# A change to a kernel

A Trainium2 kernel in Tile for eight cores. Each change is traced through the code before it is run; then its result is given, and at the end why.

## The inputs

From the reference program:

~~~python
kernel_name = 'mk_vit_tower_d1_tok_img768_r4_924ded'
~~~

The reference program's inputs, by name, type and shape, before any split over the cores:

~~~text
x: bfloat16 [8, 3, 128, 128]
L0_tok_gamma: bfloat16 [3840]
L0_tok_beta: bfloat16 [3840]
L0_tok_W: bfloat16 [3840, 192]
L0_tok_b: bfloat16 [192]
L0_attn_W_in: bfloat16 [902, 192]
L0_attn_conv_w: bfloat16 [512, 1, 4]
L0_attn_conv_b: bfloat16 [512]
L0_attn_dt_bias: bfloat16 [6]
L0_attn_A_log: bfloat16 [6]
L0_attn_D_param: bfloat16 [6]
L0_attn_norm_w: bfloat16 [384]
L0_attn_W_out: bfloat16 [192, 384]
L0_ffn_Ws: bfloat16 [192, 9]
L0_ffn_bs: bfloat16 [9]
L0_ffn_W1: bfloat16 [9, 192, 768]
L0_ffn_b1: bfloat16 [9, 768]
L0_ffn_W2: bfloat16 [9, 768, 192]
L0_ffn_b2: bfloat16 [9, 192]
~~~

## The kernel

This version passes the check below.

~~~python
from concourse import mybir, bass
import contextlib
F32 = mybir.dt.float32
BF = mybir.dt.bfloat16
U32 = mybir.dt.uint32
AF = mybir.ActivationFunctionType
OP = mybir.AluOpType
AX = mybir.AxisListType
ET = mybir.EngineType
def input_shard_spec():
    return {"x": (("core_a", "core_b", "hbm"), None, None, None)}
def bc(ap, axis, n):
    a = ap.unsqueeze(axis)
    shape = list(a.shape)
    shape[axis] = n
    return a.broadcast_to(shape)
def kernel(tc, ins, outs):
    nc = tc.nc
    ins = {k: v[tuple([slice(None)] * len(v.shape))] for k, v in ins.items()}
    x = ins["x"]
    out = outs[0][:, :, :]
    EPS = 1e-5
    es = contextlib.ExitStack()
    with es:
        cp = es.enter_context(tc.sbuf_pool(name="const", bufs=1))
        wk = es.enter_context(tc.sbuf_pool(name="work", bufs=1))
        ps = es.enter_context(tc.psum_pool(name="ps", bufs=1))
        es.enter_context(tc.manual_schedule(engines={ET.PE, ET.Activation, ET.SP, ET.DVE, ET.Pool}))
        mm, act, dve, pool, sp_q = nc.tensor.matmul, nc.scalar, nc.vector, nc.gpsimd, nc.sync
        def sb(shape, dt, name, p=wk):
            return p.tile(shape, dt, name=name)
        def zero(eng, ap2d):
            eng.memset(ap2d.bitcast(U32), 0)
        pa = ps.tile([128, 512], F32, name="pa")
        pb = ps.tile([128, 512], F32, name="pb")
        pc = ps.tile([128, 512], F32, name="pc")
        pd = ps.tile([128, 512], F32, name="pd")
        px_pool = contextlib.ExitStack()
        pxp = px_pool.enter_context(tc.psum_pool(name="pxp", bufs=1))
        pX = pxp.tile([128, 4, 2, 256], F32, name="pX")
        Xa = sb([128, 3, 3, 128], BF, "Xa")
        Xb = sb([128, 2, 3, 128], BF, "Xb")
        Wz = sb([128, 3, 192], BF, "Wz", cp)
        Wx = sb([128, 4, 192], BF, "Wx", cp)
        cwr = sb([128, 2048], BF, "cwr", cp)
        cwB = sb([128, 4, 512], BF, "cwB", cp)
        WxT0 = sb([128, 512], BF, "WxT0", cp)
        WxT1 = sb([64, 512], BF, "WxT1", cp)
        Wt = sb([128, 30, 192], BF, "Wt", cp)
        gb = sb([128, 2, 30], BF, "gb", cp)
        Wo = sb([128, 384], BF, "Wo", cp)
        Wo2 = sb([64, 384], BF, "Wo2", cp)
        w1a = sb([128, 9, 768], BF, "w1a", cp)
        w1b = sb([65, 9, 768], BF, "w1b", cp)
        w2 = sb([128, 9, 6, 192], BF, "w2", cp)
        Wdt = sb([6, 192], BF, "Wdt", cp)
        trow = sb([66, 192], BF, "trow", cp)
        WcT0 = sb([128, 4, 512], BF, "WcT0", cp)
        WcT1 = sb([65, 4, 512], BF, "WcT1", cp)
        WzT0 = sb([128, 384], BF, "WzT0", cp)
        WzT1 = sb([65, 384], BF, "WzT1", cp)
        WdtT0 = sb([128, 6], BF, "WdtT0", cp)
        WdtT1 = sb([65, 6], BF, "WdtT1", cp)
        Alog = sb([128, 6], BF, "Alog", cp)
        Dp = sb([128, 6], BF, "Dp", cp)
        nw = sb([128, 384], BF, "nw", cp)
        Ws0 = sb([128, 9], BF, "Ws0", cp)
        Ws1 = sb([65, 9], BF, "Ws1", cp)
        b2 = sb([9, 192], BF, "b2", cp)
        Win = ins["L0_attn_W_in"]
        W1, W2 = ins["L0_ffn_W1"], ins["L0_ffn_W2"]
        KC = [0, 6, 12, 18, 23, 27, 30]
        def tokrows(t, width, c0, cn):
            return bass.AP(t.tensor, t.offset + c0, [[30 * width, 8], [240 * width, 16], [1, cn]])
        xh = x[0].rearrange("c h w -> h c w")
        zz = sb([128, 512], BF, "zz", cp)
        ones = sb([128, 128], BF, "ones", cp)
        zero(dve, zz[:])
        dve.memset(ones[:], 1.0)
        zero(dve, Xb[0:1, 0].rearrange("p c w -> p (c w)"))
        zero(dve, Xb[96:128, 1].rearrange("p c w -> p (c w)"))
        dve.memset(Xa[:, 1, :, 0:1], 0.0)
        dve.memset(Xa[:, 2, :, 127:128], 0.0)
        sp_q.dma_start(out=Xa[:, 0], in_=xh)
        act.dma_start(out=cwr[0:128:32, :], in_=ins["L0_attn_conv_w"].rearrange("c o k -> o (c k)").broadcast_to([4, 2048]))
        act.dma_start(out=Xb[1:128, 0], in_=xh[0:127])
        sp_q.dma_start(out=Xb[0:127, 1], in_=xh[1:128])
        for i in range(6):
            if i == 1:
                sp_q.dma_start(out=Wx[:], in_=Win[384:896, :].rearrange("(p j) m -> p j m", j=4))
            sp_q.dma_start(out=Wt[:, KC[i]:KC[i + 1], :], in_=tokrows(ins["L0_tok_W"], 192, KC[i] * 192, (KC[i + 1] - KC[i]) * 192))
        sp_q.dma_start(out=Wz[:], in_=Win[0:384, :].rearrange("(p j) m -> p j m", j=3))
        sp_q.dma_start(out=Wo[:], in_=ins["L0_attn_W_out"][0:128, :])
        sp_q.dma_start(out=Wo2[:], in_=ins["L0_attn_W_out"][128:192, :])
        for e0 in range(0, 9, 3):
            sp_q.dma_start(out=w1a[:, e0:e0 + 3, :], in_=W1[e0:e0 + 3, 0:128, :].rearrange("e d f -> d e f"))
            sp_q.dma_start(out=w1b[0:64, e0:e0 + 3, :], in_=W1[e0:e0 + 3, 128:192, :].rearrange("e d f -> d e f"))
            if e0 == 0:
                sp_q.dma_start(out=Ws0[:], in_=ins["L0_ffn_Ws"][0:128, :])
                sp_q.dma_start(out=Ws1[0:64, :], in_=ins["L0_ffn_Ws"][128:192, :])
                sp_q.dma_start(out=Ws1[64:65, :], in_=ins["L0_ffn_bs"].unsqueeze(0))
                sp_q.dma_start(out=b2[:], in_=ins["L0_ffn_b2"])
                sp_q.dma_start(out=w1b[64:65, :, :], in_=ins["L0_ffn_b1"].unsqueeze(0))
        for e in range(9):
            sp_q.dma_start(out=w2[:, e].rearrange("p (a i) d -> p a (i d)", i=2), in_=W2[e].rearrange("(a p i) d -> p a (i d)", a=3, i=2))
        act.preload_act_table_set("natural_log_exp_and_others")
        dve.memset(trow[64:66, :], 0.0)
        Xq = sb([128, 3, 128], BF, "Xq")
        def asel(o, i, pattern, base, cm, cmp, fill=0.0):
            pool.affine_select(out=o, in_=i, pattern=pattern, base=base, channel_multiplier=cm, compare_op=cmp, fill=fill)
        def warm(n, N=512, o=None):
            for _ in range(n):
                mm((pc if o is None else o)[:, 0:N], lhsT=zz[:, 0:128], rhs=zz[:, 0:N], start=True, stop=True)
        warm(4)
        warm(1, 256)
        def taps(k, o):
            mm(o[:], lhsT=ones[32 * k:32 * k + 1, :], rhs=cwr[32 * k:32 * k + 1, k:2048:4], start=True, stop=True, tile_position=(32 * k, 0))
        for k, o in enumerate([pa, pb, pc, pd]):
            taps(k, o)
        for k, o in [(1, pb), (2, pc), (3, pd)]:
            act.copy(cwB[:, k], o[:])
        xG = sb([128, 30, 64], BF, "xG")
        ident = sb([128, 128], BF, "ident", cp)
        onef = sb([128, 8], F32, "onef", cp)
        mk = sb([128, 2, 8], F32, "mk", cp)
        mkb = sb([128, 2, 8], BF, "mkb", cp)
        mt = sb([128, 2, 8], F32, "mt", cp)
        own = mk[:, 1]
        pool.memset(onef[:], 1.0)
        asel(ident[:], ones[:], [[-1, 128]], 0, 1, OP.is_equal)
        pool.dma_start(out=gb[:, 0], in_=tokrows(ins["L0_tok_gamma"], 1, 0, 30))
        asel(own, onef[:], [[-16, 8]], 0, 1, OP.is_ge)
        asel(own, own, [[16, 8]], 15, -1, OP.is_ge)
        asel(mt[:, 0], onef[:], [[-16, 8]], 1, 1, OP.is_ge)
        asel(mt[:, 0], mt[:, 0], [[16, 8]], 14, -1, OP.is_ge)
        asel(mt[:, 1], onef[:], [[-16, 8]], -1, 1, OP.is_ge)
        asel(mt[:, 1], mt[:, 1], [[16, 8]], 16, -1, OP.is_ge)
        pool.dma_start(out=gb[:, 1], in_=tokrows(ins["L0_tok_beta"], 1, 0, 30))
        pool.memset(xG[:].bitcast(U32)[:, :, 1:32], 0)
        pool.dma_start(out=Wdt[:], in_=Win[896:902, :])
        pool.dma_start(out=trow[65:66, :], in_=ins["L0_tok_b"].unsqueeze(0))
        pool.dma_start(out=WdtT1[64:65, :], in_=ins["L0_attn_dt_bias"].unsqueeze(0))
        pool.dma_start(out=WcT1[64:65, :, :], in_=bc(ins["L0_attn_conv_b"].unsqueeze(0), 1, 4))
        pool.dma_start(out=Alog[:], in_=ins["L0_attn_A_log"].partition_broadcast(128))
        pool.dma_start(out=nw[:], in_=ins["L0_attn_norm_w"].partition_broadcast(128))
        pool.dma_start(out=Dp[:], in_=ins["L0_attn_D_param"].partition_broadcast(128))
        uT0 = sb([128, 67], BF, "uT0")
        uT1 = sb([65, 67], BF, "uT1")
        vT0 = sb([128, 64], BF, "vT0")
        vT1 = sb([65, 64], BF, "vT1")
        pool.memset(uT0[:, 0:3], 0.0)
        pool.memset(uT1[0:64, 0:3], 0.0)
        pool.memset(uT1[64:65, :], 0.25)
        zero(pool, WzT1[64:65, :])
        pool.memset(vT1[64:65, :], 1.0)
        J = sb([128, 32], BF, "J", cp)
        T = sb([128, 2, 240], BF, "T", cp)
        zero(dve, T[:].rearrange("p a m -> p (a m)"))
        onec = sb([128, 1], F32, "onec", cp)
        epst = sb([64, 1], F32, "epst", cp)
        st = sb([64, 2], BF, "st")
        xT = sb([128, 30, 64], BF, "xT")
        dve.memset(onec[:], 1.0)
        dve.memset(epst[:], EPS)
        dve.tensor_tensor(J[:], ident[:, 0:32], ident[:, 32:64], OP.add)
        dve.tensor_tensor(J[:], J[:], ident[:, 64:96], OP.add)
        dve.tensor_tensor(T[:, :, 112:128], J[:].rearrange("p (a h) -> p a h", a=2), ident[:, 96:128].rearrange("p (a h) -> p a h", a=2), OP.add)
        dve.tensor_copy(Xa[:, 1, :, 1:128], Xa[:, 0, :, 0:127])
        dve.tensor_copy(Xa[:, 2, :, 0:127], Xa[:, 0, :, 1:128])
        dve.tensor_tensor(Xq[:], Xa[:, 0], Xa[:, 0], OP.mult)
        dve.tensor_tensor(mkb[:, 1], mt[:, 0], mt[:, 1], OP.add)
        dve.tensor_copy(mkb[:, 0], own)
        dve.tensor_tensor(mk[:, 0], own, mkb[:, 1], OP.add)
        dve.tensor_copy(cwB[:, 0], pa[:])
        def patch(X, c0, n, a):
            ps0 = X[:].ap[0][0]
            for i in range(2):
                for c in range(4):
                    for g in range(4):
                        bb = X[32 * g:32 * g + 32, 0, 0, 0:1]
                        mov = bass.AP(bb.tensor, bb.offset + 4 * c + 2 * i, [[ps0, 32], [128, n], [1, 2], [16, 8]])
                        mm(pX[32 * c:32 * c + 32, g, a, c0 * 16:(c0 + n) * 16], lhsT=T[32 * g:32 * g + 32, a, 112 - 16 * i:144 - 16 * i], rhs=mov, start=(i == 0), stop=(i == 1), tile_position=(32 * g, 32 * c))
        pS = pa[:, 0:32].rearrange("p (d f t) -> p d f t", d=2, f=2)
        Lk = sb([128, 2, 2, 8, 8], F32, "Lk")
        patch(Xa, 0, 9, 0)
        patch(Xa, 0, 9, 1)
        for d, src in enumerate([Xa[:, 0], Xq[:]]):
            for c in range(3):
                mm(pS[:, d].rearrange("p f t -> p (f t)"), lhsT=src[:, c, :], rhs=mkb[:].rearrange("p f t -> p (f t)"), start=(c == 0), stop=(c == 2))
        for d in range(2):
            dve.tensor_tensor(Lk[:, d], bc(pS[:, d], 3, 8), bc(mk[:], 2, 8), OP.mult)
        patch(Xb, 9, 6, 0)
        patch(Xb, 9, 6, 1)
        act.copy(xG[:, :, 0:2], gb[:].rearrange("p t k -> p k t"))
        e2 = sb([64, 1], F32, "e2")
        nmu = sb([64, 1], F32, "nmu")
        nvar = sb([64, 1], F32, "nvar")
        lnv = sb([64, 1], F32, "lnv")
        rstd0 = sb([64, 1], F32, "rstd0")
        ev0 = sb([64, 1], F32, "ev0")
        pXv = pX[:].rearrange("p g a c -> p (g a) c")[:, :, 0:240].rearrange("p r (k b w) -> p b k r w", b=2, w=8)
        P = pa[0:64, 256:448]
        def evac(k0, k1):
            if k0 < 15 < k1:
                evac(k0, 15)
                evac(15, k1)
                return
            b = k0 // 15
            o = xT[:, k0:k1, 0:64].rearrange("p k (r w) -> p k r w", w=8)
            dve.tensor_tensor(o, pXv[:, b, k0 - b * 15:k1 - b * 15], bc(bc(gb[:, 0, k0:k1], 2, 8), 3, 8), OP.mult)
        def gm(k):
            mm(pb[64:128, 0:192], lhsT=xG[:, k, :], rhs=Wt[:, k, :], start=(k == 0), stop=(k == 29))
        def pmm(c):
            for k in range(KC[c], KC[c + 1]):
                if k + 3 < 30:
                    gm(k + 3)
                mm(P, lhsT=xT[:, k, 0:64], rhs=Wt[:, k, :], start=(k == 0), stop=False)
        pst = pc[:, 128:160].bitcast(BF)
        stT = sb([66, 64], BF, "stT")
        gbw = sb([66, 192], BF, "gbw")
        pxt0 = pd[:, 0:256].bitcast(BF)
        pxt1 = pd[0:64, 256:512].bitcast(BF)
        for j in range(4):
            nc.tensor.transpose(pxt0[:, j * 128:(j + 1) * 128], Wx[:, j, 0:128], ident[:])
        for j in range(4):
            nc.tensor.transpose(pxt1[:, j * 128:(j + 1) * 128], Wx[:, j, 128:192], ident[:])
        for k in range(3):
            gm(k)
        act.copy(WxT1[:].rearrange("m (p j) -> m j p", j=4), pxt1.rearrange("m (j p) -> m j p", j=4))
        evac(0, 3)
        evac(3, KC[1])
        pool.tensor_tensor(WcT1[0:64, 0:3], bc(WxT1[:], 1, 3), cwB[0:64, 0:3], OP.mult)
        U = sb([128, 64], BF, "U", cp)
        Ls = sb([128, 64], BF, "Ls", cp)
        expA = sb([128, 3], F32, "expA")
        UA = sb([128, 3, 64], F32, "UA", cp)
        DI = sb([128, 3, 64], BF, "DI", cp)
        for r in range(2):
            hf = slice(r * 64, r * 64 + 64)
            asel(U[hf], ones[hf, 0:64], [[1, 64]], 0, -1, OP.is_ge)
            asel(Ls[hf], ones[hf, 0:64], [[-1, 64]], 0, 1, OP.is_gt)
        evac(KC[1], KC[2])
        evac(KC[2], KC[3])
        pmm(0)
        for d in range(2):
            for f in range(2):
                mm(pc[0:64, d:d + 1], lhsT=Lk[:, d, f].rearrange("p a b -> p (a b)"), rhs=onec[:], start=(f == 0), stop=(f == 1))
        pmm(1)
        pmm(2)
        dve.tensor_scalar(nmu[:], pc[0:64, 0:1], -1.0 / 3840, None, OP.mult)
        dve.tensor_scalar(e2[:], pc[0:64, 1:2], 1.0 / 3840, EPS, OP.mult, OP.add)
        dve.tensor_scalar(st[:, 0:1], pc[0:64, 0:1], -1.0 / 3840, None, OP.mult)
        dve.scalar_tensor_tensor(nvar[:], nmu[:], nmu[:], e2[:], OP.mult, OP.subtract)
        act.copy(WxT0[:].rearrange("m (p j) -> m j p", j=4), pxt0.rearrange("m (j p) -> m j p", j=4))
        act.activation(lnv[:], nvar[:], AF.Ln, scale=-1.0)
        act.activation(st[:, 1:2], lnv[:], AF.Exp, scale=0.5)
        act.activation(rstd0[:], lnv[:], AF.Exp, scale=-0.5)
        evac(KC[3], KC[4])
        evac(KC[4], KC[5])
        evac(KC[5], KC[6])
        pmm(3)
        nc.tensor.transpose(pst[64:66, :], st[:], ident[0:64, 0:64], tile_position=(0, 64))
        for r in range(2):
            hf = slice(r * 64, r * 64 + 64)
            act.activation(expA[hf], Alog[hf, r:6:2], AF.Exp)
        pool.tensor_scalar(WdtT1[64:65, :], WdtT1[64:65, :], 4.0, None, OP.mult)
        pool.tensor_scalar(expA[:], expA[:], -1.0, None, OP.mult)
        pool.tensor_tensor(UA[:], bc(expA[:], 2, 64), bc(U[:], 1, 3), OP.mult)
        dve.tensor_scalar(ev0[:], nvar[:], -EPS, None, OP.mult)
        dve.tensor_tensor(WcT0[:, 0:2], bc(WxT0[:], 1, 2), cwB[:, 0:2], OP.mult)
        dve.tensor_copy(stT[64:66, :], pst[64:66, :])
        for r in range(2):
            hf = slice(r * 64, r * 64 + 64)
            asel(DI[hf], bc(Dp[hf, r:6:2], 2, 64), [[0, 3], [-1, 64]], 0, 1, OP.is_equal)
        pool.tensor_tensor(Wo[:], Wo[:], nw[:], OP.mult)
        pool.tensor_tensor(Wo2[:], Wo2[:], nw[0:64, :], OP.mult)
        pmm(4)
        pmm(5)
        dve.tensor_tensor(gbw[64:66, :], pb[64:66, 0:192], trow[64:66, :], OP.add)
        dve.tensor_tensor(WcT0[:, 2], WxT0[:], cwB[:, 2], OP.mult)
        pzt0 = pd[:, 0:192].bitcast(BF)
        pzt1 = pc[0:64, 256:448].bitcast(BF)
        for j in range(3):
            nc.tensor.transpose(pzt1[:, j * 128:(j + 1) * 128], Wz[:, j, 128:192], ident[:])
        mm(P, lhsT=stT[64:66, :], rhs=gbw[64:66, :], start=False, stop=True)
        px_pool.close()
        ps2 = es.enter_context(tc.psum_pool(name="ps2", bufs=1))
        put = ps2.tile([128, 512], F32, name="put")
        junk = ps2.tile([128, 512], F32, name="junk")
        pe_ = ps2.tile([128, 512], F32, name="pe_")
        pf_ = ps2.tile([128, 512], F32, name="pf_")
        halves = [slice(0, 64), slice(64, 128)]
        bn = sb([64, 6], F32, "bn")
        mv = sb([64, 2], F32, "mv")
        l1 = sb([64, 1], F32, "l1")
        r1 = sb([64, 1], F32, "r1")
        u = sb([64, 192], BF, "u")
        dr1 = sb([64, 64], BF, "dr1")
        h0 = sb([64, 192], F32, "h0")
        dve.bn_stats(bn[:], P)
        dve.bn_aggr(mv[:], bn[:])
        for j in range(3):
            nc.tensor.transpose(pzt0[:, j * 128:(j + 1) * 128], Wz[:, j, 0:128], ident[:])
        pwd = pd[:, 256:288].bitcast(BF)
        nc.tensor.transpose(pwd[:, 0:6], Wdt[:, 0:128], ident[0:6, 0:6])
        nc.tensor.transpose(pwd[0:64, 8:14], Wdt[:, 128:192], ident[0:6, 0:6])
        warm(3, 512, pe_)
        act.copy(WzT1[0:64, :].rearrange("m (p j) -> m j p", j=3), pzt1.rearrange("m (j p) -> m j p", j=3))
        act.activation(l1[:], mv[:, 1:2], AF.Ln, bias=ev0[:])
        act.activation(r1[:], l1[:], AF.Exp, scale=-0.5)
        dve.tensor_scalar(u[:], P, mv[:, 0:1], None, OP.subtract)
        dve.tensor_copy(WdtT0[:], pwd[:, 0:6])
        dve.tensor_copy(WdtT1[0:64, :], pwd[0:64, 8:14])
        dve.tensor_scalar(dr1[:], ident[0:64, 0:64], r1[:], None, OP.mult)
        mm(put[:, 0:64], lhsT=u[:, 0:128], rhs=dr1[:], start=True, stop=True)
        mm(junk[0:64, 64:128], lhsT=u[:, 128:192], rhs=dr1[:], start=True, stop=True)
        warm(1, 512, pe_)
        act.copy(uT0[:, 3:67], put[:, 0:64])
        act.copy(uT1[0:64, 3:67], junk[0:64, 64:128])
        dve.tensor_tensor(WcT0[:, 3], WxT0[:], cwB[:, 3], OP.mult)
        dve.tensor_tensor(WcT1[0:64, 3], WxT1[:], cwB[0:64, 3], OP.mult)
        act.copy(WzT0[:].rearrange("m (p j) -> m j p", j=3), pzt0.rearrange("m (j p) -> m j p", j=3))
        U0 = uT0[:, 3:67]
        U1 = uT1[:, 3:67]
        pdt = put[:, 64:67]
        pBC = pf_[:, 0:64]
        px = pc[:, 0:192]
        pz = pb[:, 256:448]
        pseg = junk[:, 128:320]
        pG = pf_[:, 128:192]
        def pairs(o, terms, first=True, last=True):
            for i, (l, w) in enumerate(terms):
                for r in range(2):
                    mm(o[halves[r]], lhsT=l, rhs=w(r), start=(first and i == 0), stop=(last and i == len(terms) - 1))
        pairs(pdt, [(U0, lambda r: WdtT0[:, r:6:2]), (U1, lambda r: WdtT1[:, r:6:2])])
        def xw(k, wc):
            return lambda r: wc[:, k, 0:384].rearrange("p (h two c) -> p two h c", two=2, c=64)[:, r]
        for k in range(4):
            mm(pBC, lhsT=WcT0[:, k, 384:512], rhs=uT0[:, k:k + 64], start=(k == 0), stop=False)
        for k in range(4):
            mm(pBC, lhsT=WcT1[:, k, 384:512], rhs=uT1[:, k:k + 64], start=False, stop=(k == 3))
        for j in range(3):
            mm(pb[:, 256 + j * 64:320 + j * 64], lhsT=WzT0[:, j * 128:(j + 1) * 128], rhs=U0, start=True, stop=False)
            mm(pb[:, 256 + j * 64:320 + j * 64], lhsT=WzT1[:, j * 128:(j + 1) * 128], rhs=U1, start=False, stop=True)
        pairs(px, [(uT0[:, k:k + 64], xw(k, WcT0)) for k in range(4)], last=False)
        pairs(px, [(uT1[:, k:k + 64], xw(k, WcT1)) for k in range(4)], first=False)
        dta = sb([128, 3], F32, "dta")
        dte = sb([128, 3], F32, "dte")
        dtl = sb([128, 3], F32, "dtl")
        dt = sb([128, 3], F32, "dt")
        rA = sb([128, 3, 64], BF, "rA")
        Udt = sb([128, 3, 64], F32, "Udt")
        def sig(src, n, name):
            e = sb([128, n], F32, name)
            dve.tensor_scalar(e[:], src, -1.0, 60.0, OP.mult, OP.min)
            return e
        def ex(e):
            act.activation(e[:], e[:], AF.Exp)
        def ln1(e):
            act.activation(e[:], e[:], AF.Ln, bias=1.0)
        def exn(e):
            act.activation(e[:], e[:], AF.Exp, scale=-1.0)
        E = sb([128, 3, 64], BF, "E")
        WoT = sb([128, 3, 192], BF, "WoT", cp)
        BC = sb([64, 2, 64], BF, "BC")
        xs = sb([128, 3, 64], BF, "xs")
        Gu = sb([128, 3, 64], BF, "Gu")
        M = sb([128, 3, 64], BF, "M")
        sz = sb([128, 192], BF, "sz")
        act.activation(dta[:], pdt, AF.Abs)
        act.activation(dte[:], dta[:], AF.Exp, scale=-1.0)
        act.activation(dtl[:], dte[:], AF.Ln, bias=1.0)
        sBC = sig(pBC, 64, "sBC")
        szg = sig(pz, 192, "szg")
        dve.scalar_tensor_tensor(dt[:], pdt, 0.0, dtl[:], OP.max, OP.add)
        ex(sBC)
        dve.tensor_tensor(rA[:], bc(dt[:], 2, 64), UA[:], OP.mult)
        pool.tensor_tensor(Udt[:], bc(dt[:], 2, 64), bc(U[:], 1, 3), OP.mult)
        m0 = sb([64, 1], F32, "m0")
        v0e = sb([64, 1], F32, "v0e")
        r0q = sb([64, 1], F32, "r0q")
        pool.tensor_tensor(m0[:], mv[:, 0:1], rstd0[:], OP.mult)
        pool.tensor_tensor(r0q[:], rstd0[:], rstd0[:], OP.mult)
        pool.tensor_tensor(v0e[:], mv[:, 1:2], r0q[:], OP.mult)
        pool.tensor_scalar(v0e[:], v0e[:], EPS, None, OP.add)
        hTs = [sb([128, 448], BF, f"hT{i}") for i in range(5)]
        for t in hTs:
            pool.memset(t[:, 384:448], 0.0)
        I2 = sb([128, 64], BF, "I2", cp)
        for r in range(2):
            pool.tensor_copy(I2[r * 64:r * 64 + 64, :], ident[r * 64:r * 64 + 64, r * 64:r * 64 + 64])
        iota9 = sb([128, 9], F32, "iota9", cp)
        pool.iota(iota9[:], [[1, 9]], base=0, channel_multiplier=0, allow_small_or_imprecise_dtypes=True)
        for r in range(2):
            mm(pseg[halves[r]], lhsT=Ls[halves[r]], rhs=rA[halves[r]].rearrange("p h l -> p (h l)"), start=True, stop=True)
        ln1(sBC)
        sx = sig(px, 192, "sx")
        ex(szg)
        exn(sBC)
        ln1(szg)
        ex(sx)
        act.activation(E[:].rearrange("p h l -> p (h l)"), pseg, AF.Exp)
        ln1(sx)
        dve.tensor_tensor(BC[:, 0], sBC[0:64, :], pBC[0:64], OP.mult)
        dve.tensor_tensor(BC[:, 1], sBC[64:128, :], pBC[64:128], OP.mult)
        for r in range(2):
            mm(pG[halves[r]], lhsT=BC[:, 0], rhs=BC[:, 1], start=True, stop=True)
        pot = pd[:].bitcast(BF)
        for j in range(3):
            nc.tensor.transpose(pot[:, j * 192:j * 192 + 128], Wo[:, j * 128:(j + 1) * 128], ident[:])
        for j in range(3):
            nc.tensor.transpose(pot[:, j * 192 + 128:j * 192 + 192], Wo2[:, j * 128:(j + 1) * 128], ident[0:64, 0:64])
        warm(2, 512, pe_)
        exn(sx)
        exn(szg)
        act.copy(WoT[:], pot[:, 0:576].rearrange("p (j d) -> p j d", j=3))
        act.activation(h0[:], P, AF.Copy, scale=rstd0[:])
        dve.tensor_tensor(Gu[:], bc(pG, 1, 3), Udt[:], OP.mult)
        dve.tensor_tensor(M[:], E[:], Gu[:], OP.mult)
        dve.tensor_tensor(xs[:].rearrange("p h c -> p (h c)"), sx[:], px, OP.mult)
        dve.tensor_tensor(sz[:], szg[:], pz, OP.mult)
        h0c = sb([64, 192], F32, "h0c")
        pool.tensor_scalar(h0c[:], h0[:], m0[:], None, OP.subtract)
        py = pf_[:, 256:448]
        for j in range(3):
            for i, w in enumerate([DI, M]):
                for r in range(2):
                    mm(pf_[halves[r], 256 + j * 64:320 + j * 64], lhsT=xs[halves[r], j, :], rhs=w[halves[r], j, :], start=(i == 0), stop=(i == 1))
        warm(1, 512, pe_)
        gT = sb([128, 3, 64], BF, "gT")
        sq = sb([128, 3, 64], BF, "sq")
        vq = sb([64, 1], F32, "vq")
        rq = sb([64, 1], F32, "rq")
        h1 = sb([64, 192], F32, "h1")
        pO = pe_[0:64, 0:192]
        pq = pa[0:64, 0:1]
        dve.tensor_tensor(gT[:].rearrange("p j t -> p (j t)"), py, sz[:], OP.mult)
        dve.tensor_tensor(sq[:], gT[:], gT[:], OP.mult)
        for j in range(3):
            mm(pO, lhsT=gT[:, j, :], rhs=WoT[:, j, :], start=(j == 0), stop=(j == 2))
        for j in range(3):
            mm(pq, lhsT=sq[:, j, :], rhs=ones[:, 0:1], start=(j == 0), stop=(j == 2))
        bnO = sb([64, 6], F32, "bnO")
        mvO = sb([64, 2], F32, "mvO")
        hO = sb([64, 192], F32, "hO")
        cO = sb([64, 1], F32, "cO")
        c2 = sb([64, 1], F32, "c2")
        ve2 = sb([64, 1], F32, "ve2")
        r2 = sb([64, 1], F32, "r2")
        v = sb([64, 192], BF, "v")
        dr2 = sb([64, 64], BF, "dr2")
        Oc = sb([64, 192], F32, "Oc")
        act.activation(vq[:], pq, AF.Ln, scale=1.0 / 384, bias=epst[:])
        act.activation(rq[:], vq[:], AF.Exp, scale=-0.5)
        dve.bn_stats(bnO[:], pO)
        dve.scalar_tensor_tensor(hO[:], pO, 2.0 / 192, h0c[:], OP.mult, OP.mult, accum_out=cO[:])
        dve.bn_aggr(mvO[:], bnO[:])
        dve.scalar_tensor_tensor(c2[:], mvO[:, 1:2], rq[:], cO[:], OP.mult, OP.add)
        dve.tensor_scalar(Oc[:], pO, mvO[:, 0:1], None, OP.subtract)
        act.activation(ve2[:], c2[:], AF.Ln, scale=rq[:], bias=v0e[:])
        act.activation(r2[:], ve2[:], AF.Exp, scale=-0.5)
        act.preload_act_table_set("gelu_and_others")
        dve.scalar_tensor_tensor(v[:], Oc[:], rq[:], h0c[:], OP.mult, OP.add)
        dve.tensor_scalar(dr2[:], ident[0:64, 0:64], r2[:], None, OP.mult)
        warm(6, 512, pd)
        mm(put[:, 0:64], lhsT=v[:, 0:128], rhs=dr2[:], start=True, stop=True)
        mm(junk[0:64, 0:64], lhsT=v[:, 128:192], rhs=dr2[:], start=True, stop=True)
        dve.tensor_copy(vT0[:], put[:, 0:64])
        dve.tensor_copy(vT1[0:64, :], junk[0:64, 0:64])
        dve.scalar_tensor_tensor(h1[:], pO, rq[:], h0[:], OP.mult, OP.add)
        phs = [pc, pd, pe_, pf_]
        def hid(j):
            return slice((j // 2) * 256 + j % 2, (j // 2) * 256 + 256, 2)
        def w1mm(e):
            ph = phs[e % 4]
            for j in range(6):
                mm(ph[:, j * 64:(j + 1) * 64], lhsT=w1a[:, e, hid(j)], rhs=vT0[:], start=True, stop=False)
                mm(ph[:, j * 64:(j + 1) * 64], lhsT=w1b[:, e, hid(j)], rhs=vT1[:], start=False, stop=True)
        def gelu(e):
            act.activation(hTs[e % 5][:, 0:384], phs[e % 4][:, 0:384], AF.Gelu)
        lg = sb([128, 9], F32, "lg")
        m8 = sb([128, 8], F32, "m8")
        hm = sb([128, 1], F32, "hm")
        ix = sb([128, 8], U32, "ix")
        th = sb([128, 9], F32, "th")
        ixf = sb([128, 1], F32, "ixf")
        den = sb([128, 9], F32, "den")
        rden = sb([128, 9], F32, "rden")
        exs = sb([128, 9], F32, "exs")
        sm = sb([128, 1], F32, "sm")
        pe = sb([128, 1], F32, "pe")
        we = sb([128, 9], F32, "we")
        ope = sb([128, 1], F32, "ope")
        web = sb([64, 9], BF, "web")
        wT = sb([9, 64], BF, "wT")
        osb = sb([64, 192], BF, "osb")
        pl = pa[:, 0:9]
        pwT = put[0:9, 64:96].bitcast(BF)
        pb2 = junk[0:64, 0:192]
        for r in range(2):
            mm(pl[halves[r]], lhsT=vT0[:], rhs=Ws0[:], start=True, stop=False)
            mm(pl[halves[r]], lhsT=vT1[:], rhs=Ws1[:], start=False, stop=True)
        w1mm(0)
        w1mm(1)
        dve.tensor_copy(lg[:], pl)
        dve.max(m8[:], lg[:])
        dve.tensor_scalar(hm[:], m8[:, 0:1], -0.5, None, OP.mult)
        dve.max_index(ix[:], m8[:], lg[:])
        gelu(0)
        act.activation(th[:], lg[:], AF.Tanh, scale=0.5, bias=hm[:])
        gelu(1)
        w1mm(2)
        w1mm(3)
        gelu(2)
        gelu(3)
        oh = sb([128, 9], F32, "oh")
        dve.tensor_copy(ixf[:], ix[:, 0:1])
        dve.tensor_scalar(oh[:], iota9[:], ixf[:], None, OP.is_equal)
        dve.tensor_scalar(oh[:, 0:1], oh[:, 0:1], -1.0, None, OP.add)
        dve.tensor_scalar(den[:], th[:], -1.0, 1.0, OP.mult, OP.add)
        dve.reciprocal(rden[:], den[:])
        dve.scalar_tensor_tensor(exs[:], th[:], 1.0, rden[:], OP.add, OP.mult, accum_out=sm[:])
        dve.reciprocal(pe[:], sm[:])
        dve.tensor_scalar(we[:, 0:1], oh[:, 0:1], pe[:], 1.0, OP.mult, OP.add)
        dve.tensor_scalar(we[:, 1:9], oh[:, 1:9], pe[:], None, OP.mult)
        acc2 = [sb([128, 192], F32, f"acc{i}") for i in range(2)]
        accb = [sb([128, 192], BF, f"accb{i}") for i in range(2)]
        tb = [sb([128, 192], BF, f"tb{i}") for i in range(2)]
        th8 = [sb([128, 96], BF, f"th8{i}") for i in range(2)]
        def w2mm(e):
            po = ([pa, pb][e % 2] if e < 6 else phs[e % 4])[:, 256:448]
            if e == 8:
                for i in range(2):
                    ph = phs[i][:, 256:352]
                    for jj in range(3):
                        for r in range(2):
                            j = 2 * jj + r
                            mm(ph[halves[r]], lhsT=hTs[3][:, j * 64:j * 64 + 64], rhs=w2[:, 8, j, i * 96:i * 96 + 96], start=(jj == 0), stop=(jj == 2))
                    if i == 0:
                        act.activation(th8[0][:], ph, AF.Copy, scale=we[:, 8:9])
                    else:
                        dve.tensor_scalar(th8[1][:], ph, we[:, 8:9], None, OP.mult)
                return
            for jj in range(3):
                for r in range(2):
                    j = 2 * jj + r
                    mm(po[halves[r]], lhsT=hTs[e % 5][:, j * 64:j * 64 + 64], rhs=w2[:, e, j, :], start=(jj == 0), stop=(jj == 2))
            i = e % 2
            if e == 6:
                act.activation(tb[0][:], po, AF.Copy, scale=we[:, e:e + 1])
            elif e == 7:
                dve.tensor_scalar(tb[1][:], po, we[:, e:e + 1], None, OP.mult)
            elif e < 2:
                dve.tensor_scalar(acc2[i][:], po, we[:, e:e + 1], None, OP.mult)
            else:
                dve.scalar_tensor_tensor((accb if e >= 4 else acc2)[i][:], po, we[:, e:e + 1], acc2[i][:], OP.mult, OP.add)
        dve.tensor_copy(web[:], we[0:64, :])
        for w2s, w1s in [((0, 1), (4, 5)), ((2, 3), (6, 7)), ((4,), (8,)), ((5, 6, 7, 8), ())]:
            for f in w2s:
                w2mm(f)
            for f in w1s:
                w1mm(f)
                gelu(f)
            if w2s[0] == 0:
                nc.tensor.transpose(pwT, web[:], ident[0:64, 0:64])
                dve.tensor_copy(wT[:], pwT)
            elif w2s[0] == 2:
                mm(pb2, lhsT=wT[:], rhs=b2[:], start=True, stop=False)
        for t in [accb[0], accb[1], tb[0], tb[1]]:
            mm(pb2, lhsT=I2[:], rhs=t[:], start=False, stop=False)
        for i in range(2):
            mm(pb2[:, i * 96:i * 96 + 96], lhsT=I2[:], rhs=th8[i][:], start=False, stop=(i == 1))
        dve.tensor_tensor(osb[:], pb2, h1[:], OP.add)
        every = sb([32, 8, 384], BF, "every")
        with tc.collective(replica_groups=[list(range(8))], shared_outs=[every[:]], sems=1) as cc:
            (recv,) = cc.sems
            inc = cc.remote_dma_broadcast_einops(every[:], osb[:], remote_sem=recv, repeat="R (p i) f -> S p R (i f)", sizes={"i": 2})
            cc.wait_inc(recv, inc, acquire=[every[:]])
        sp_q.dma_start(out=out.rearrange("b (p i) d -> p b (i d)", i=2), in_=every[:])
~~~

## The check

Each version is built for the chip and then run in the instruction-level simulator with its race detector on. The run must end, and the outputs must be finite and agree with the reference within bounds. A version can fail by a data race, a semaphore race, a deadlock, NaN or inf, wrong values, a read of memory that it has not written, or a refusal by the build. The simulator fills memory that was never written with NaN and refuses most reads of bytes that still belong to an earlier tile. Tile gives a tile its slot at its first write; tiles of one tag take their slots in the order in which the code first writes them, while other ready work may be reordered; a deadlock over slots is found when the kernel is built. The race detector takes semaphore waits and drains, with what follows from them, as order. Queue order serves between TensorE's matmuls and transposes, except in the row-tile case below; on another engine it does not order a compute instruction's write after an earlier compute instruction's read, whatever the distance. It also counts as data races, when nothing orders them, two engines on one PSUM bank and 32-partition quadrant, reads included; two matmuls from different row tiles of one tiling mode into one bank and quadrant; and two Pool instructions in which different Q7 cores both read or both write the same 16 partitions, the cores being counted from each operand's start partition. A wait on an engine's compute instruction covers its earlier compute instructions. Most reads of SBUF or PSUM bytes last written under another tensor's name are refused, padding included.

## Change 1, to the kernel above

~~~diff
--- before.py
+++ after.py
@@ -74,19 +74,15 @@
             return bass.AP(t.tensor, t.offset + c0, [[30 * width, 8], [240 * width, 16], [1, cn]])
         xh = x[0].rearrange("c h w -> h c w")
         zz = sb([128, 512], BF, "zz", cp)
-        ones = sb([128, 128], BF, "ones", cp)
+        ones = sb([128, 132], BF, "ones", cp)
         zero(dve, zz[:])
         dve.memset(ones[:], 1.0)
-        zero(dve, Xb[0:1, 0].rearrange("p c w -> p (c w)"))
-        zero(dve, Xb[96:128, 1].rearrange("p c w -> p (c w)"))
         dve.memset(Xa[:, 1, :, 0:1], 0.0)
         dve.memset(Xa[:, 2, :, 127:128], 0.0)
         sp_q.dma_start(out=Xa[:, 0], in_=xh)
         act.dma_start(out=cwr[0:128:32, :], in_=ins["L0_attn_conv_w"].rearrange("c o k -> o (c k)").broadcast_to([4, 2048]))
-        act.dma_start(out=Xb[1:128, 0], in_=xh[0:127])
-        sp_q.dma_start(out=Xb[0:127, 1], in_=xh[1:128])
         for i in range(6):
-            if i == 1:
+            if i == 2:
                 sp_q.dma_start(out=Wx[:], in_=Win[384:896, :].rearrange("(p j) m -> p j m", j=4))
             sp_q.dma_start(out=Wt[:, KC[i]:KC[i + 1], :], in_=tokrows(ins["L0_tok_W"], 192, KC[i] * 192, (KC[i + 1] - KC[i]) * 192))
         sp_q.dma_start(out=Wz[:], in_=Win[0:384, :].rearrange("(p j) m -> p j m", j=3))
@@ -114,28 +110,30 @@
         warm(4)
         warm(1, 256)
         def taps(k, o):
-            mm(o[:], lhsT=ones[32 * k:32 * k + 1, :], rhs=cwr[32 * k:32 * k + 1, k:2048:4], start=True, stop=True, tile_position=(32 * k, 0))
-        for k, o in enumerate([pa, pb, pc, pd]):
-            taps(k, o)
-        for k, o in [(1, pb), (2, pc), (3, pd)]:
-            act.copy(cwB[:, k], o[:])
+            mm(o[:], lhsT=ones[32 * k:32 * k + 1, 0:128], rhs=cwr[32 * k:32 * k + 1, k:2048:4], start=True, stop=True, tile_position=(32 * k, 0))
+        identP = sb([128, 132], BF, "identP", cp)
+        ident = identP[:, 2:130]
+        for d, o in enumerate([pc, pd]):
+            mm(o[:, 0:384], lhsT=identP[:, 1 + 2 * d:129 + 2 * d], rhs=Xa[:, 0].rearrange("p c w -> p (c w)"), start=True, stop=True)
+        taps(0, pa)
+        taps(1, pb)
+        act.copy(Xb[:, 0].rearrange("p c w -> p (c w)"), pc[:, 0:384])
         xG = sb([128, 30, 64], BF, "xG")
-        ident = sb([128, 128], BF, "ident", cp)
         onef = sb([128, 8], F32, "onef", cp)
         mk = sb([128, 2, 8], F32, "mk", cp)
         mkb = sb([128, 2, 8], BF, "mkb", cp)
         mt = sb([128, 2, 8], F32, "mt", cp)
         own = mk[:, 1]
         pool.memset(onef[:], 1.0)
-        asel(ident[:], ones[:], [[-1, 128]], 0, 1, OP.is_equal)
         pool.dma_start(out=gb[:, 0], in_=tokrows(ins["L0_tok_gamma"], 1, 0, 30))
+        asel(identP[:], ones[:], [[-1, 132]], 2, 1, OP.is_equal)
+        pool.dma_start(out=gb[:, 1], in_=tokrows(ins["L0_tok_beta"], 1, 0, 30))
         asel(own, onef[:], [[-16, 8]], 0, 1, OP.is_ge)
         asel(own, own, [[16, 8]], 15, -1, OP.is_ge)
         asel(mt[:, 0], onef[:], [[-16, 8]], 1, 1, OP.is_ge)
         asel(mt[:, 0], mt[:, 0], [[16, 8]], 14, -1, OP.is_ge)
         asel(mt[:, 1], onef[:], [[-16, 8]], -1, 1, OP.is_ge)
         asel(mt[:, 1], mt[:, 1], [[16, 8]], 16, -1, OP.is_ge)
-        pool.dma_start(out=gb[:, 1], in_=tokrows(ins["L0_tok_beta"], 1, 0, 30))
         pool.memset(xG[:].bitcast(U32)[:, :, 1:32], 0)
         pool.dma_start(out=Wdt[:], in_=Win[896:902, :])
         pool.dma_start(out=trow[65:66, :], in_=ins["L0_tok_b"].unsqueeze(0))
@@ -171,7 +169,7 @@
         dve.tensor_tensor(mkb[:, 1], mt[:, 0], mt[:, 1], OP.add)
         dve.tensor_copy(mkb[:, 0], own)
         dve.tensor_tensor(mk[:, 0], own, mkb[:, 1], OP.add)
-        dve.tensor_copy(cwB[:, 0], pa[:])
+        dve.tensor_copy(Xb[:, 1].rearrange("p c w -> p (c w)"), pd[:, 0:384])
         def patch(X, c0, n, a):
             ps0 = X[:].ap[0][0]
             for i in range(2):
@@ -180,18 +178,23 @@
                         bb = X[32 * g:32 * g + 32, 0, 0, 0:1]
                         mov = bass.AP(bb.tensor, bb.offset + 4 * c + 2 * i, [[ps0, 32], [128, n], [1, 2], [16, 8]])
                         mm(pX[32 * c:32 * c + 32, g, a, c0 * 16:(c0 + n) * 16], lhsT=T[32 * g:32 * g + 32, a, 112 - 16 * i:144 - 16 * i], rhs=mov, start=(i == 0), stop=(i == 1), tile_position=(32 * g, 32 * c))
-        pS = pa[:, 0:32].rearrange("p (d f t) -> p d f t", d=2, f=2)
+        pS = pX[:, 0, :, 240:256].rearrange("p d (f t) -> p d f t", f=2)
         Lk = sb([128, 2, 2, 8, 8], F32, "Lk")
         patch(Xa, 0, 9, 0)
         patch(Xa, 0, 9, 1)
+        act.copy(xG[:, :, 0:2], gb[:].rearrange("p t k -> p k t"))
+        act.copy(cwB[:, 0], pa[:])
+        act.copy(cwB[:, 1], pb[:])
+        patch(Xb, 9, 6, 0)
+        patch(Xb, 9, 6, 1)
         for d, src in enumerate([Xa[:, 0], Xq[:]]):
             for c in range(3):
                 mm(pS[:, d].rearrange("p f t -> p (f t)"), lhsT=src[:, c, :], rhs=mkb[:].rearrange("p f t -> p (f t)"), start=(c == 0), stop=(c == 2))
-        for d in range(2):
-            dve.tensor_tensor(Lk[:, d], bc(pS[:, d], 3, 8), bc(mk[:], 2, 8), OP.mult)
-        patch(Xb, 9, 6, 0)
-        patch(Xb, 9, 6, 1)
-        act.copy(xG[:, :, 0:2], gb[:].rearrange("p t k -> p k t"))
+        warm(1, 512, pc)
+        taps(2, pc)
+        taps(3, pd)
+        act.copy(cwB[:, 2], pc[:])
+        act.copy(cwB[:, 3], pd[:])
         e2 = sb([64, 1], F32, "e2")
         nmu = sb([64, 1], F32, "nmu")
         nvar = sb([64, 1], F32, "nvar")
@@ -215,20 +218,38 @@
                 if k + 3 < 30:
                     gm(k + 3)
                 mm(P, lhsT=xT[:, k, 0:64], rhs=Wt[:, k, :], start=(k == 0), stop=False)
-        pst = pc[:, 128:160].bitcast(BF)
+        pst = pd[:, 128:160].bitcast(BF)
         stT = sb([66, 64], BF, "stT")
         gbw = sb([66, 192], BF, "gbw")
-        pxt0 = pd[:, 0:256].bitcast(BF)
-        pxt1 = pd[0:64, 256:512].bitcast(BF)
+        for k in range(3):
+            gm(k)
+        evac(0, 3)
+        evac(3, KC[1])
+        for d in range(2):
+            dve.tensor_tensor(Lk[:, d], bc(pS[:, d], 3, 8), bc(mk[:], 2, 8), OP.mult)
+        evac(KC[1], KC[2])
+        evac(KC[2], KC[3])
+        pmm(0)
+        pxt0 = pc[:, 0:256].bitcast(BF)
+        pxt1 = pc[0:64, 256:512].bitcast(BF)
         for j in range(4):
             nc.tensor.transpose(pxt0[:, j * 128:(j + 1) * 128], Wx[:, j, 0:128], ident[:])
         for j in range(4):
             nc.tensor.transpose(pxt1[:, j * 128:(j + 1) * 128], Wx[:, j, 128:192], ident[:])
-        for k in range(3):
-            gm(k)
         act.copy(WxT1[:].rearrange("m (p j) -> m j p", j=4), pxt1.rearrange("m (j p) -> m j p", j=4))
-        evac(0, 3)
-        evac(3, KC[1])
+        for d in range(2):
+            for f in range(2):
+                mm(pd[0:64, d:d + 1], lhsT=Lk[:, d, f].rearrange("p a b -> p (a b)"), rhs=onec[:], start=(f == 0), stop=(f == 1))
+        pmm(1)
+        pmm(2)
+        dve.tensor_scalar(nmu[:], pd[0:64, 0:1], -1.0 / 3840, None, OP.mult)
+        dve.tensor_scalar(e2[:], pd[0:64, 1:2], 1.0 / 3840, EPS, OP.mult, OP.add)
+        dve.tensor_scalar(st[:, 0:1], pd[0:64, 0:1], -1.0 / 3840, None, OP.mult)
+        dve.scalar_tensor_tensor(nvar[:], nmu[:], nmu[:], e2[:], OP.mult, OP.subtract)
+        act.activation(lnv[:], nvar[:], AF.Ln, scale=-1.0)
+        act.activation(st[:, 1:2], lnv[:], AF.Exp, scale=0.5)
+        act.activation(rstd0[:], lnv[:], AF.Exp, scale=-0.5)
+        act.copy(WxT0[:].rearrange("m (p j) -> m j p", j=4), pxt0.rearrange("m (j p) -> m j p", j=4))
         pool.tensor_tensor(WcT1[0:64, 0:3], bc(WxT1[:], 1, 3), cwB[0:64, 0:3], OP.mult)
         U = sb([128, 64], BF, "U", cp)
         Ls = sb([128, 64], BF, "Ls", cp)
@@ -239,22 +260,6 @@
             hf = slice(r * 64, r * 64 + 64)
             asel(U[hf], ones[hf, 0:64], [[1, 64]], 0, -1, OP.is_ge)
             asel(Ls[hf], ones[hf, 0:64], [[-1, 64]], 0, 1, OP.is_gt)
-        evac(KC[1], KC[2])
-        evac(KC[2], KC[3])
-        pmm(0)
-        for d in range(2):
-            for f in range(2):
-                mm(pc[0:64, d:d + 1], lhsT=Lk[:, d, f].rearrange("p a b -> p (a b)"), rhs=onec[:], start=(f == 0), stop=(f == 1))
-        pmm(1)
-        pmm(2)
-        dve.tensor_scalar(nmu[:], pc[0:64, 0:1], -1.0 / 3840, None, OP.mult)
-        dve.tensor_scalar(e2[:], pc[0:64, 1:2], 1.0 / 3840, EPS, OP.mult, OP.add)
-        dve.tensor_scalar(st[:, 0:1], pc[0:64, 0:1], -1.0 / 3840, None, OP.mult)
-        dve.scalar_tensor_tensor(nvar[:], nmu[:], nmu[:], e2[:], OP.mult, OP.subtract)
-        act.copy(WxT0[:].rearrange("m (p j) -> m j p", j=4), pxt0.rearrange("m (j p) -> m j p", j=4))
-        act.activation(lnv[:], nvar[:], AF.Ln, scale=-1.0)
-        act.activation(st[:, 1:2], lnv[:], AF.Exp, scale=0.5)
-        act.activation(rstd0[:], lnv[:], AF.Exp, scale=-0.5)
         evac(KC[3], KC[4])
         evac(KC[4], KC[5])
         evac(KC[5], KC[6])
~~~

### Trace

1. The hunks in order.
   - `ones` grows to [128, 132]. Two zeroings of `Xb` edges and two `Xb` loads go. The `Wx` load moves from trip i == 1 to i == 2.
   - `taps` slices `ones[..., 0:128]`. New `identP` [128, 132] BF with `ident = identP[:, 2:130]`. Two matmuls write `pc`, `pd` columns 0:384. Taps 0 and 1 go to `pa`, `pb`. ACT copies `pc` to `Xb[:, 0]`. The select that builds the identity is now `asel(identP[:], ones[:], [[-1, 132]], 2, 1, ...)`. The beta load moves earlier on Pool.
   - DVE copies `pd` to `Xb[:, 1]` in place of `cwB[:, 0]`.
   - `pS` moves from `pa` to `pX[:, 0, :, 240:256]`. The `xG` copy and the `cwB` copies are re-ordered, with `patch(Xb, ...)` before the `pS` matmuls. Taps 2 and 3 come after a `warm` into `pc`.
   - `pst` moves to `pd`, and `pxt0`/`pxt1` move to `pc`. The statistics move to `pd[0:64, 0:2]`. `Lk`, `evac`, `gm` and `pmm` are re-ordered, and the old block is removed.

2. Shift arithmetic. `asel` keeps 1.0 where 2 + p - m == 0, so column m = p + 2. `ident = identP[:, 2:130]` then has its one at column p, the plain identity. For d = 0, `identP[:, 1:129]` has column j at m = 1 + j, hence p = j - 1, and a matmul computes lhsT.T @ rhs, so output row j is x row j - 1, with row 0 all zero. For d = 1, `identP[:, 3:131]` gives p = j + 1, with row 127 zero. These equal the removed loads `xh[0:127]` into rows 1:128 and `xh[1:128]` into rows 0:127 plus the zeroed edges. The largest column, 131, is inside 132. The mathematics agrees.

3. Shapes of those matmuls. K = 128, M = 128, N = 384 in bf16, output 384 fp32 = 1536 bytes, inside one 2 KiB bank. `Xa[:, 0]` is [128, 3, 128], written by `sp_q.dma_start(out=Xa[:, 0], in_=xh)` before. The moving operand has a writer.

4. The stationary operand: who writes `identP` before it is read? The new code runs in this order: `identP = sb([128, 132], BF, "identP", cp)`, then `ident = identP[:, 2:130]`, then for d = 0, 1 `mm(o[:, 0:384], lhsT=identP[:, 1 + 2 * d:129 + 2 * d], ...)`. `sb` only calls `p.tile`; it writes nothing. The sole writer is `asel(identP[:], ones[:], [[-1, 132]], 2, 1, OP.is_equal)`, which the code emits later, after `taps(0, pa)`, `taps(1, pb)`, the `act.copy` to `Xb[:, 0]`, `pool.memset(onef[:], 1.0)` and the gamma load.

5. Can Pool's select still be waited for by the matmul? Dependencies come from the access history as instructions are traced. At the matmul, `identP` has no write in its history, so no read-after-write wait is made. When `asel` is traced, the earlier matmul reads are in the history, so the edge runs the other way: the select is a write after a read and waits for the matmuls. The order fixed by the code is read first, then write. No schedule gives the matmuls the identity.

6. Is there an earlier writer under another name? The old `ident` tile is gone, and its `asel` is replaced by the one quoted. A search of the lines before the matmul finds `zz`, `ones`, `Xb`, `Xa`, `cwr`, weights and `trow` written, not `identP`. Tile gives a slot at the first write, and here the first use is a read with no write at all. The bytes are therefore never-written memory, or the tile has no placed slot when read. The finding stands for d = 0, the first trip, and equally for d = 1.

7. The remaining places. `Xb` coverage: the `act.copy` writes all of `Xb[:, 0]` and the DVE copy all of `Xb[:, 1]`, both ahead of `patch(Xb, 9, 6, 0)`. With good sources, the removed zeroing would not be missed.

8. `pS` placement. `pX` [128, 4, 2, 256] F32 gives each g 2 × 256 × 4 = 2048 bytes, one bank. `patch` uses columns up to (9 + 6) × 16 = 240 in each half, so 240:256 is free. Does the `start=True` of `pS` hurt? It clears written bits over bank 0, not data, and every `patch` group in that bank has ended by then, since both `patch(Xb, ...)` calls come before. The next start, for d = 1, follows the last matmul of d = 0. The values survive.

9. `evac` reads `[:, :, 0:240]` and `Lk` reads 240:256, both on DVE; no TensorE write to `pX` follows, so no bank conflict arises there.

10. `pc` and `pd` reuse. `pc` is read into `Xb[:, 0]`, then overwritten by `warm(1, 512, pc)` and `taps(2, pc)`; copied to `cwB[:, 2]`; then holds `pxt0`/`pxt1`. `pd` is read into `Xb[:, 1]`, takes `taps(3, pd)`, then `pd[0:64, 0:2]`, then `pst` in rows 64:66. Each overwrite is a tracked write after a read in trace order, and Tile serialises a same-bank pair of engines within a tensor. `pzt1` in `pc` follows both `WxT` copies, and `pzt0` in `pd` follows the `stT` copy.

11. `cwB` readers: `WcT1[0:64, 0:3]` and `WcT0` use copies traced earlier. `gm` reads `xG`, whose `act.copy` now precedes it, and `gb` has both its loads before that. `Wx` at i == 2 still precedes its transposes. `ident[:]` on an access pattern is a plain slice. The two grown tiles add 32 bytes each per partition once padded, too little to matter.

12. Weighing. Steps 7 to 11 leave no second fault. Step 4 is certain on every schedule: two matmuls take their weights from `identP` before its only writer. A simulator that fills unwritten memory with NaN, or the builder at a read with no slot, meets that first, ahead of any NaN in `Xb` spreading through `patch`. The forecast is a failure by a read of memory never written, with a smaller chance that it is reported as a build refusal.

Verdict before the run: it reads memory that it has not written, or goes out of bounds (chance of passing: 3 in 100).

### Result

The version read memory that it had not written, or went out of bounds.

~~~text
concourse.bass_interp.WorkerFailure: Worker process crashed during simulation: 1 (exit code 1), 2 (exit code 1), 3 (exit code 1), 4 (exit code 1), 5 (exit code 1), 6 (exit code 1), 7 (exit code 1), 8 (exit code 1)
Worker 1 raised RuntimeError: Attempt to read data for sbuf tensor identP_188 (id: 38) accessed memory that's uninitialized
(The other workers' errors are in this exception's `raised`, and on stderr.)
~~~

## Trying a fix

Step 4 of the trace found it: `identP_188` is the tile `identP`, which both shift matmuls read before its only writer, `asel(identP[:], ...)`, is traced. All eight workers fail alike. The select must precede those matmuls, so it moves directly after the tile's creation.

~~~diff
--- before.py
+++ after.py
@@ -114,4 +114,5 @@
         identP = sb([128, 132], BF, "identP", cp)
         ident = identP[:, 2:130]
+        asel(identP[:], ones[:], [[-1, 132]], 2, 1, OP.is_equal)
         for d, o in enumerate([pc, pd]):
             mm(o[:, 0:384], lhsT=identP[:, 1 + 2 * d:129 + 2 * d], rhs=Xa[:, 0].rearrange("p c w -> p (c w)"), start=True, stop=True)
@@ -127,5 +128,4 @@
         pool.memset(onef[:], 1.0)
         pool.dma_start(out=gb[:, 0], in_=tokrows(ins["L0_tok_gamma"], 1, 0, 30))
-        asel(identP[:], ones[:], [[-1, 132]], 2, 1, OP.is_equal)
         pool.dma_start(out=gb[:, 1], in_=tokrows(ins["L0_tok_beta"], 1, 0, 30))
         asel(own, onef[:], [[-16, 8]], 0, 1, OP.is_ge)
~~~

The select now writes all 132 columns before either matmul is traced, so each gets a wait on Pool. Its source `ones` is filled earlier by DVE, so no circular wait arises, and no tile is added. The remaining risk is a hidden fault in the moved `pS`, `pc` or `pd` uses; their written columns, bank placement and traced order look sound, so a pass is expected. Chance of passing: 88 in 100.

The patched version passed the check.

The run confirms that, with the select ahead of both shift matmuls, the version passes as a whole, though not on a chip. "All eight workers fail alike" goes past the message: all eight exit with code 1, but only worker 1's error is printed. The patch cures the fault, keeps the change's aim and gives up only the places of `pool.memset(onef[:], 1.0)` and of the gamma load ahead of the select on Pool. The two hunks work as one move.

## Why change 1 failed

The deciding rule comes from the code's order: dependencies are tracked from the access history as instructions are traced, so outside loops a read gets a wait from this tracking for a write only if that write is traced before it. Before the change, `Xb` was filled by loads and zeroings, and `asel(ident[:], ...)` stood ahead of every use of `ident`. The fault lies in the order of the code, not in the simulator's check alone: in this order the matmul would multiply `Xa` by whatever bytes SBUF held.

The trace in hindsight. The forecast was right, and by the real cause. Steps 4 and 5 decided it, and they hold. Two details are false, and neither bears on the verdict. Step 2 calls 131 the largest column, but the slice `identP[:, 3:131]` ends at column 130. Step 6 lists `Xb` among the tiles written before the matmul, but the change removes its zeroings and loads, so its first write is the later `act.copy` from `pc`. The message settles step 6's doubt whether a slotless read would be refused by the build: the simulator ran and stopped on uninitialized bytes. The pass of the patched version, which keeps the new `pS` place and the `pc` and `pd` reuse, agrees with steps 7 to 11 in the simulator.

To carry over. When a change makes an instruction read a tile earlier than before, find the writer of the bytes it reads and check that the code emits that write before the read, whichever engines the two run on; an order traced read-first is kept that way, never reversed into a wait.
